# A change to a kernel

A Trainium2 kernel in Tile for eight cores. Each change is traced through the code before it is run; then its result is given, and at the end why.

## The inputs

From the reference program:

~~~python
kernel_name = 'mk_seq_preln_d2_jaxref_r8_3d6d4e'
~~~

The reference program's inputs, by name, type and shape, before any split over the cores:

~~~text
L0_attn_x: bfloat16 [1, 2048, 128]
L0_attn_w_qkv: bfloat16 [384, 128]
L0_attn_w_proj: bfloat16 [128, 128]
L0_attn_q_norm_w: bfloat16 [8]
L0_attn_k_norm_w: bfloat16 [8]
L0_ffn_w_freq_real: bfloat16 [128, 128]
L0_ffn_w_freq_imag: bfloat16 [128, 128]
L0_ffn_bias: bfloat16 [128]
L1_attn_Wq: bfloat16 [128, 128]
L1_attn_bq: bfloat16 [128]
L1_attn_Wk: bfloat16 [128, 128]
L1_attn_bk: bfloat16 [128]
L1_attn_Wv: bfloat16 [128, 128]
L1_attn_bv: bfloat16 [128]
L1_attn_Wo: bfloat16 [128, 128]
L1_attn_bo: bfloat16 [128]
L1_attn_stdp: bfloat16 [16]
L1_ffn_Wq: bfloat16 [128, 2560]
L1_ffn_Wkv: bfloat16 [128, 5120]
L1_ffn_Ws: bfloat16 [128, 40]
L1_ffn_Wd: bfloat16 [128, 40]
L1_ffn_Wo: bfloat16 [64, 640]
~~~

## The kernel

This version passes the check below. Parts that the changes do not touch are left out, as marked.

~~~python
import numpy as np
import ml_dtypes
import concourse.bass as bass
from concourse import mybir
from concourse.ap import AP
F32 = mybir.dt.float32
BF = mybir.dt.bfloat16
F16 = mybir.dt.float16
FR = mybir.dt.float32r
ALU = mybir.AluOpType
ACTF = mybir.ActivationFunctionType
AX = mybir.AxisListType
GROUPS = [list(range(8))]
NEG = -30000.0
LO_SUM = 1e-30
HI_SUM = 1e25
I32 = mybir.dt.int32
CORE = ("core_a", "core_b", "hbm")
def input_shard_spec():
    return {
        "L1_ffn_Wq": (None, CORE),
    }
def bc(ap, shape):
    return ap.to_broadcast(list(shape))
def fast_path(tc, nc, ins, out):
    V, S, G, T, SP = nc.vector, nc.scalar, nc.gpsimd, nc.tensor, nc.sync
    PE_ONLY = {mybir.EngineType.PE}
# ... lines 28 to 58 left out
    with tc.sbuf_pool(name="cp", bufs=1) as cp, tc.sbuf_pool(name="wk", bufs=2) as wk:
        xs = cp.tile([128, 16, 128], BF, name="xs")
# ... lines 61 to 63 left out
        w3 = cp.tile([48, 128], BF, name="w3")
        cst = cp.tile([128, 514], BF, name="cst")
        perm = cp.tile([48, 112], F32, name="perm")
        cs_sb = cp.tile([128, 16, 16], F32, name="cs_sb")
        qkw = cp.tile([128, 2, 8], BF, name="qkw")
        wcol = cp.tile([48, 1], BF, name="wcol")
# ... lines 70 to 83 left out
        dft = cp.tile([128, 768], F32, name="dft")
        SP.dma_start(out=dft[:], in_=dft_d[:])
        sq = {}
        for nm in ["L0_ffn_w_freq_real", "L0_ffn_w_freq_imag", "L0_attn_w_proj", "L1_attn_Wo"]:
            sq[nm] = cp.tile([128, 128], BF, name=nm)
            SP.dma_start(out=sq[nm][:], in_=ins[nm][:, :])
        kvqw = cp.tile([128, 3, 128], BF, name="kvqw")
        for i, nm in enumerate(["L1_attn_Wk", "L1_attn_Wv", "L1_attn_Wq"]):
            SP.dma_start(out=kvqw[:, i, :], in_=ins[nm][:, :])
        bia = cp.tile([128, 5, 128], BF, name="bia")
        for i, nm in enumerate(["L0_ffn_bias", "L1_attn_bk", "L1_attn_bv", "L1_attn_bq", "L1_attn_bo"]):
            SP.dma_start(out=bia[:, i, :], in_=ins[nm].partition_broadcast(128))
        stdb = cp.tile([128, 1], BF, name="stdb")
        std = ins["L1_attn_stdp"]
        SP.dma_start(out=stdb[:], in_=AP(std.tensor, 0, [[1, 16], [0, 8], [1, 1]]))
        xo = cp.tile([128, 2, 128], BF, name="xo")
        SP.dma_start(out=xo[:], in_=x[0][bass.ds(pid * 256, 256), :].rearrange("(a p) d -> p a d", a=2))
        wcf = cp.tile([128, 960], BF, name="wcf")
# ... lines 102 to 105 left out
        wgb = cp.tile([128, 80], BF, name="wgb")
        SP.dma_start(out=wgb[:, 0:40], in_=ins["L1_ffn_Wd"][:, :])
        SP.dma_start(out=wgb[:, 40:80], in_=ins["L1_ffn_Ws"][:, :])
        wos = cp.tile([128, 3, 128], BF, name="wos")
        G.memset(wos[:], 0.0)
        wo5 = ins["L1_ffn_Wo"].rearrange("d (e m) -> d e m", e=5)
        SP.dma_start(out=wos[0:64, :, :], in_=wo5[:, 0:5:2, :])
        SP.dma_start(out=wos[64:128, 0:2, :], in_=wo5[:, 1:4:2, :])
        ident = cst[:, 0:128]
        keep = cst[:, 128:256]
        maskq = cst[:, 256:384]
        blkm = dft[:, 256:384]
        identf = dft[:, 384:512]
        QT = cp.tile([128, 2048], F16, name="QT")
        KT = cp.tile([128, 2048], F16, name="KT")
        sgq = cp.tile([128, 16, 2, 64], F16, name="sgq")
        sgk = cp.tile([128, 16, 2, 64], F16, name="sgk")
        va = cp.tile([128, 4096], FR, name="va")
        va4 = va[:].rearrange("p (t h f) -> p t h f", t=16, h=2)
        mc = cp.tile([128, 128], F16, name="mc")
        oh2 = [cp.tile([81, 512], F32, name=f"oh{i}") for i in range(2)]
        G.memset(va[:].bitcast(F32), 0.0)
        G.memset(va4[:, :, :, 8:9].bitcast(F32), 1.0)
        V.memset(sgq[:], 0.0)
        V.memset(sgk[:], 0.0)
        V.memset(sgk[:, :, :, 32:33], 1.0)
        KQ = cp.tile([128, 16, 2, 128], BF, name="KQ")
        SP.dma_start(out=KQ[64:128].rearrange("p t a f -> p (t a f)"), in_=zero_d[:])
        G.memset(mc[:], 0.0)
        ident16 = cp.tile([128, 128], F16, name="ident16")[:]
        V.tensor_copy(ident16, ident)
        epsc = cp.tile([128, 3], F32, name="epsc")
        G.memset(epsc[:, 0:1], 1e-5)
        G.memset(epsc[:, 1:2], 1e-6)
        G.memset(epsc[:, 2:3], 1.0)
        wpT = cp.tile([128, 128], F32, name="wpT")
        woT = cp.tile([128, 128], F32, name="woT")
        kvqT = cp.tile([128, 384], F32, name="kvqT")
        Mf = cp.tile([128, 128], F32, name="Mf")
        wg = cp.tile([128, 80], F32, name="wg")
        wgc = cp.tile([128, 80], F32, name="wgc")
        Os = cp.tile([128, 8, 16, 2], F32, name="Os")
        recs = cp.tile([128, 48], F32, name="recs")
        with tc.psum_pool(name="psA", bufs=1) as ps, tc.manual_schedule(engines=PE_ONLY):
            def xtile(dtype=F32):
                return ps.tile([128, 1024 if dtype == F32 else 2048], dtype, name="X", tag="X", bufs=2)
            def misc(dtype=F32):
                turn[0] += 1
                return ps.tile([128, 512 if dtype == F32 else 1024], dtype, name="Z", tag=f"acc{turn[0] % 4}", bufs=1)
            turn = [3]
            zer = cp.tile([128, 272], BF, name="zer")
            G.memset(zer[:], 0.0)
            wm = cp.tile([48, 1], F32, name="wm")
            wc = cp.tile([48, 128], F32, name="wc")
            wcw = cp.tile([48, 128], F32, name="wcw")
            def weights_T():
                pw = misc()
                T.matmul(pw[:, 0:32], wc[:], perm[:, 0:32], start=True, stop=True)
                T.matmul(pw[:, 32:96], wcw[0:32, :], perm[0:32, 32:96], start=True, stop=True)
                T.matmul(pw[:, 96:112], wc[:], perm[:, 96:112], start=True, stop=True)
                V.tensor_copy(wcT[:, 0, :], pw[:, 0:112])
                V.tensor_tensor(wcT[:, 1, :], pw[:, 0:112], wcT[:, 0, :], ALU.subtract)
            wcT = cp.tile([128, 2, 112], F16, name="wcT")
            xT = cp.tile([128, 2048], BF, name="xT")
            uus = cp.tile([128, 4, 5, 4], F32, name="uus")
            ees = cp.tile([128, 4, 4], F32, name="ees")
            rst = cp.tile([128, 16], F32, name="rst")
            def prep_x(c):
                pt = xtile(BF)
                for i in range(4):
                    T.transpose(pt[:, i * 128:(i + 1) * 128], xs[:, 4 * c + i, :], ident)
                S.copy(xT[:, c * 512:(c + 1) * 512], pt[:, 0:512])
                st = wk.tile([128, 4, 6], F32, name="st")
                mv = wk.tile([128, 4, 2], F32, name="mv")
                for i in range(4):
                    V.bn_stats(st[:, i, :], xs[:, 4 * c + i, :])
                    V.bn_aggr(mv[:, i, :], st[:, i, :])
                V.tensor_scalar(uus[:, c, 4, :], mv[:, :, 1], 1e-5, None, ALU.add)
                V.tensor_scalar(ees[:, c, :], mv[:, :, 1], 1e-5, 1e-6, ALU.add, ALU.mult)
            def prep_z(c, tag=None):
                z = misc() if tag is None else ps.tile([128, 512], F32, name="Z", tag=tag, bufs=1)
                zv = z[:, 0:448].rearrange("p (t f) -> p t f", t=4)
                for i in range(4):
                    tok = xT[:, (4 * c + i) * 128:(4 * c + i + 1) * 128]
                    for k in range(2):
                        T.matmul(zv[:, i, :], tok, wcT[:, k, :], start=(k == 0), stop=(k == 1))
                sqv = wk.tile([128, 4, 32], F32, name="sqv")
                S.activation(sqv[:], zv[:, :, 0:32], ACTF.Square)
                ss = wk.tile([128, 4, 4], F32, name="ss")
                V.tensor_reduce(ss[:], sqv[:].rearrange("p t (g d) -> p t g d", d=8), AX.X, ALU.add)
                ee = ees[:, c, :]
                uu = uus[:, c]
                V.scalar_tensor_tensor(uu[:, 0:4, :], ss[:], 0.125, bc(ee.unsqueeze(2), [128, 4, 4]), ALU.mult, ALU.add)
                S.activation(uu, uu, ACTF.Ln)
                rr = wk.tile([128, 5, 4], F32, name="rr")
                S.activation(rr[:], uu, ACTF.Exp, scale=-0.5)
                m1 = wk.tile([128, 4, 4, 8], F32, name="m1")
                m2 = wk.tile([128, 4, 4, 8], F32, name="m2")
                csl = cs_sb[:, 4 * c:4 * c + 4, :].unsqueeze(2)
                V.tensor_tensor(m1[:], zv[:, :, 32:64].rearrange("p t (g d) -> p t g d", d=8),
                                bc(csl[:, :, :, 0:8], [128, 4, 4, 8]), ALU.mult)
                V.tensor_tensor(m2[:], zv[:, :, 64:96].rearrange("p t (g d) -> p t g d", d=8),
                                bc(csl[:, :, :, 8:16], [128, 4, 4, 8]), ALU.mult)
                V.tensor_tensor(m1[:], m1[:], m2[:], ALU.add)
                for sgx, g0, hi, lo in ((sgq, 0, slice(0, 32, 16), slice(8, 32, 16)), (sgk, 2, slice(0, 16, 8), slice(16, 32, 8))):
                    dst = sgx[:, 4 * c:4 * c + 4].rearrange("p t g f -> p (t g) f")
                    nb = 0 if hi.step == 16 else 1
                    src = wk.tile([128, 4, 2, 8], F32, name=f"src{nb}")
                    V.tensor_tensor(src[:], m1[:, :, g0:g0 + 2, :], bc(rr[:, 0:4, g0:g0 + 2].unsqueeze(3), [128, 4, 2, 8]), ALU.mult)
                    sv = bc(src[:].rearrange("p t g d -> p (t g) d").unsqueeze(2), [128, 8, 2, 8])
                    if nb == 0:
                        dh = dst[:, :, 0:32].rearrange("p n (r l d) -> p n r l d", r=2, l=2)[:, :, :, 0, :]
                        dl = dst[:, :, 0:32].rearrange("p n (r l d) -> p n r l d", r=2, l=2)[:, :, :, 1, :]
                    else:
                        dh = dst[:, :, 0:16].rearrange("p n (r d) -> p n r d", r=2)
                        dl = dst[:, :, 16:32].rearrange("p n (r d) -> p n r d", r=2)
                    V.tensor_copy(dh, sv)
                    V.tensor_tensor(dl, sv, dh, ALU.subtract)
                vf = wk.tile([128, 4, 2, 8], F32, name="vf")
                V.tensor_tensor(vf[:], zv[:, :, 96:112].rearrange("p t (h d) -> p t h d", h=2),
                                bc(rr[:, 4, :].unsqueeze(2).unsqueeze(3), [128, 4, 2, 8]), ALU.mult)
                G.tensor_copy(va4[:, 4 * c:4 * c + 4, :, 0:8], vf[:])
                G.tensor_tensor(va4[:, 4 * c:4 * c + 4, :, 9:17], vf[:], va4[:, 4 * c:4 * c + 4, :, 0:8], ALU.subtract)
            def prep_t(c):
                pt2 = xtile(F16)
                for i in range(4):
                    T.transpose(pt2[:, i * 128:(i + 1) * 128], sgq[:, 4 * c + i].rearrange("p g f -> p (g f)"), ident16)
                    T.transpose(pt2[:, 1024 + i * 128:1152 + i * 128], sgk[:, 4 * c + i].rearrange("p g f -> p (g f)"), ident16)
                cc = slice(c * 512, (c + 1) * 512)
                V.tensor_copy(QT[:, cc], pt2[:, 0:512])
                if c == 0:
                    S.copy(KT[:, cc], pt2[:, 1024:1536])
                else:
                    V.tensor_copy(KT[:, cc], pt2[:, 1024:1536])
            sg1 = cp.tile([128, 1], F32, name="sg1")
            wr = cp.tile([128, 3, 128], F32, name="wr")
            uv = cp.tile([128, 2, 128], F32, name="uv")
            kvqf = cp.tile([128, 3, 128], F32, name="kvqf")
            kvqm = cp.tile([128, 3], F32, name="kvqm")
            Cc, Sc, C0 = dft[:, 0:128], dft[:, 128:256], dft[:, 512:640]
            def sideP():
                G.tensor_copy(wr[:, 0, :], sq["L0_ffn_w_freq_real"][:])
                G.tensor_copy(wr[:, 1, :], sq["L0_ffn_w_freq_imag"][:])
                G.tensor_scalar(wr[:, 2, :], wr[:, 0, :], -1.0, None, ALU.mult)
                G.tensor_copy(wg[:], wgb[:])
            def side0():
                G.tensor_copy(sg1[:], stdb[:])
                S.activation(sg1[:], sg1[:], ACTF.Exp, scale=-1.0)
                G.tensor_scalar(sg1[:], sg1[:], 1.0, None, ALU.add)
                V.reciprocal(sg1[:], sg1[:])
                for i in range(3):
                    S.activation(kvqf[:, i, :], kvqw[:, i, :], ACTF.Copy, accum_out=kvqm[:, i:i + 1])
                G.tensor_scalar(kvqm[:], kvqm[:], 1.0 / 128, None, ALU.mult)
                G.tensor_tensor(kvqf[:], kvqw[:], bc(kvqm[:].unsqueeze(2), [128, 3, 128]), ALU.subtract)
            side_tag = [None]
            def sidet(dtype=F32):
                if side_tag[0] is None:
                    return misc(dtype)
                return ps.tile([128, 512 if dtype == F32 else 1024], dtype, name="sd", tag=side_tag[0], bufs=1)
            def tr_w(dst, src, scale=None):
                pt = sidet(BF if src.dtype == BF else F32)
                T.transpose(pt[:, 0:128], src, ident if src.dtype == BF else identf)
                if scale is None:
                    V.tensor_copy(dst, pt[:, 0:128])
                else:
                    V.tensor_scalar(dst, pt[:, 0:128], scale, None, ALU.mult)
            def side1():
                pu = sidet()
                T.matmul(pu[:, 0:128], wr[:, 0, :], C0, start=True, stop=False)
                T.matmul(pu[:, 0:128], wr[:, 1, :], Sc, start=False, stop=True)
                T.matmul(pu[:, 128:256], wr[:, 1, :], C0, start=True, stop=False)
                T.matmul(pu[:, 128:256], wr[:, 2, :], Sc, start=False, stop=True)
                S.copy(uv[:, 0, :], pu[:, 0:128])
                S.activation(uv[:, 1, :], pu[:, 128:256], ACTF.Copy, scale=-1.0)
            def side2():
                pm = sidet()
                T.matmul(pm[:, 0:128], uv[:, 0, :], Cc, start=True, stop=False)
                T.matmul(pm[:, 0:128], uv[:, 1, :], Sc, start=False, stop=True)
                S.activation(Mf[:], pm[:, 0:128], ACTF.Copy, scale=1.0 / 128)
            def side3():
                pg = sidet()
                T.matmul(pg[:, 0:80], dft[:, 640:768], wg[:], start=True, stop=True)
                S.copy(wgc[:], pg[:, 0:80])
            sides = [lambda: tr_w(wpT[:], sq["L0_attn_w_proj"][:]), side1, side3, side2,
                     lambda: tr_w(kvqT[:, 0:128], kvqf[:, 0, :]),
                     lambda: tr_w(kvqT[:, 128:256], kvqf[:, 1, :]),
                     lambda: tr_w(kvqT[:, 256:384], kvqf[:, 2, :]),
                     lambda: tr_w(woT[:], sq["L1_attn_Wo"][:], sg1[:])]
            prep_x(0)
            V.reduce_sum(wm[:], w3[:], axis=AX.X)
            V.tensor_scalar(wm[:], wm[:], 1.0 / 128, None, ALU.mult)
            V.tensor_scalar(wc[:], w3[:], wm[:], None, ALU.subtract)
            V.tensor_scalar(wcw[0:32, :], wc[0:32, :], wcol[0:32, :], None, ALU.mult)
            prep_x(1)
            weights_T()
            qkm = cp.tile([128, 4], F32, name="qkm")
            V.tensor_reduce(qkm[:, 0:2], qkw[:], AX.X, ALU.max, apply_absolute_value=True)
            V.tensor_scalar(qkm[:, 2:3], qkm[:, 0:1], qkm[:, 1:2], -0.6 * 8.0 ** 0.5, ALU.mult, ALU.mult)
            V.tensor_copy(sgq[:, 1:16, :, 32], bc(qkm[:, 2:3].unsqueeze(1), [128, 15, 2]))
            def warm(n):
                pw_ = xtile()
                for _ in range(n):
                    T.matmul(pw_[:, 0:384], ident, cst[:, 0:384], start=True, stop=True)
            prep_z(0)
            sideP()
            wt = misc()
            def warm2(n):
                for _ in range(n):
                    T.matmul(wt[:, 0:384], ident, cst[:, 0:384], start=True, stop=True)
            warm2(5)
            prep_t(0)
            warm2(3)
            def first_rows():
                pm0 = xtile()
                for h in range(2):
                    T.matmul(pm0[:, h * 512:h * 512 + 128], QT[64 * h:64 * h + 64, 0:128], KT[64 * h:64 * h + 64, 0:128], start=True, stop=True)
                for h in range(2):
                    T.matmul(pm0[:, h * 512:h * 512 + 128], ident, maskq, start=False, stop=True, skip_group_check=True)
                V.tensor_reduce(mc[:, 32:97:64], pm0[:].rearrange("p (h k) -> p h k", h=2)[:, :, 0:128], AX.X, ALU.max, negate=True)
            def first_rows2():
                pt0 = misc(F16)
                T.transpose(pt0[:, 0:128], mc[:], ident16)
                V.tensor_copy(QT[32:33, 0:128], pt0[32:33, 0:128])
                V.tensor_copy(QT[96:97, 0:128], pt0[96:97, 0:128])
            accs_ = []
            def score(c, grp):
                p = xtile()
                W = 0
                for (j, off, q0, w) in grp:
                    for h in range(2):
                        hs = slice(64 * h, 64 * h + 64)
                        T.matmul(p[:, h * 512 + off:h * 512 + off + w], KT[hs, j * 128:(j + 1) * 128],
                                 QT[hs, c * 512 + q0:c * 512 + q0 + w], start=True, stop=True)
                    if j == 0 and c == 0:
                        for h in range(2):
                            T.matmul(p[:, h * 512:h * 512 + 128], ident, cst[:, 384:512], start=False, stop=True, skip_group_check=True)
                    W = max(W, off + w)
                P = wk.tile([128, 2, 512], FR, name="P", bufs=6)
                S.activation(P[:, :, 0:W], p[:].rearrange("p (h f) -> p h f", h=2)[:, :, 0:W], ACTF.Exp)
                for (j, off, q0, w) in grp:
                    if j >= 4 * c and j > 0:
                        V.scalar_tensor_tensor(P[:, :, off:off + 128], P[:, :, off:off + 128], 3e38,
                                               bc(keep.unsqueeze(1), [128, 2, 128]), ALU.min, ALU.mult)
                return P
            def values(c, grp, P):
                for (j, off, q0, w) in grp:
                    if j == 0:
                        accs_[:] = [ps.tile([128, 512], F32, name="acc", tag=f"acc{2 * (c % 2) + k}", bufs=1) for k in range(2)]
                    for h in range(2):
                        for half in range(2):
                            ks = slice(64 * half, 64 * half + 64)
                            v0 = (2 * j + h) * 128 - 64 * h
                            T.matmul(accs_[half][:, q0:q0 + w], va[ks, v0:v0 + 128], P[ks, h, off:off + w],
                                     start=(j == 0 and h == 0), stop=True, skip_group_check=True)
            def gather_heads(c):
                oh = oh2[c % 2]
                for hh in ((slice(0, 512),) if c < 3 else (slice(0, 256), slice(256, 512))):
                    if c == 3:
                        S.copy(oh[:, hh], accs_[0][0:81, hh])
                    else:
                        V.tensor_copy(oh[:, hh], accs_[0][0:81, hh])
                    V.tensor_tensor(oh[:, hh], oh[:, hh], accs_[1][0:81, hh], ALU.add)
                if c == 3:
                    warm(3)
                st = {}
                def part(k):
                    if k == 0:
                        st["po"] = ps.tile([128, 512], F32, name="po", tag=f"acc{2 * (c % 2)}", bufs=1)
                    po = st["po"]
                    for t_ in (2 * k, 2 * k + 1):
                        T.transpose(po[:, t_ * 81:t_ * 81 + 81], oh[:, t_ * 128:(t_ + 1) * 128], identf[0:81, 0:81])
                    if k == 1:
                        pov = po[:, 0:324].rearrange("p (t f) -> p t f", t=4)
                        rv = recs[:, 8 * c:8 * c + 8].rearrange("p (t h) -> p t h", t=4)
                        V.reciprocal(rv, pov[:, :, 8:73:64])
                        hl = wk.tile([128, 4, 2, 8], F32, name="hl")
                        for h in range(2):
                            S.copy(hl[:, :, h], pov[:, :, 64 * h + 9:64 * h + 17])
                            V.tensor_tensor(hl[:, :, h], hl[:, :, h], pov[:, :, 64 * h:64 * h + 8], ALU.add)
                        for a in range(2):
                            V.tensor_tensor(Os[:, 2 * c:2 * c + 2, :, a].rearrange("p s (h d) -> p s h d", h=2),
                                            hl[:, a::2], bc(rv[:, a::2].unsqueeze(3), [128, 2, 2, 8]), ALU.mult)
                return [lambda: part(0), lambda: part(1)]
            seq = []
            for c in range(4):
                gl = [[(j, 0, 0, 512)] for j in range(4 * c + 1)]
                gl.append([(4 * c + 1, 0, 128, 384), (4 * c + 3, 384, 384, 128)])
                gl.append([(4 * c + 2, 0, 256, 256)])
                for k, grp in enumerate(gl):
                    seq.append((c, grp, k == len(gl) - 1))
            hooks = {1: [lambda: prep_t(1)], 2: [lambda: prep_z(2, "acc3")], 4: [lambda: prep_x(3)], 6: [lambda: prep_t(2)],
                     7: [side0], 9: [lambda: prep_z(3, "acc1")], 14: [lambda: prep_t(3)]}
            first_rows()
            warm2(1)
            sides[0]()
            prep_z(1)
            first_rows2()
            warm2(1)
            prep_x(2)
            pend, folds = [], []
            for k_, f_, t_ in ((8, sides[1], "acc0"), (15, sides[3], "acc3"), (17, sides[2], "acc3"), (19, sides[4], "acc3"),
                               (25, sides[5], "acc1"), (27, sides[6], "acc1"), (29, sides[7], "acc1")):
                hooks.setdefault(k_, []).append(lambda f_=f_, t_=t_: (side_tag.__setitem__(0, t_), f_()))
            def retire():
                c, grp, last, P = pend.pop(0)
                values(c, grp, P)
                if last:
                    f = gather_heads(c)
                    folds.append([3, f[0]])
                    folds.append([4, f[1]])
            for k, (c, grp, last) in enumerate(seq):
                pend.append((c, grp, last, score(c, grp)))
                busy = False
                for f in hooks.pop(k, []):
                    f()
                    busy = True
                for f in folds:
                    f[0] -= 1
                while folds and folds[0][0] <= 0:
                    folds.pop(0)[1]()
                    busy = True
                for _ in range(2):
                    if len(pend) > (4 if busy else 2):
                        retire()
            while pend:
                retire()
            for f in folds:
                f[1]()
        with tc.psum_pool(name="psR", bufs=1) as ps, tc.manual_schedule(engines=PE_ONLY):
            def atile(dtype=F32):
                return ps.tile([128, 512 if dtype == F32 else 1024], dtype, name="A", tag="A", bufs=6)
            def warm(src, n):
                pw_ = ps.tile([128, 512], F32, name="W", tag="W", bufs=1)
                for _ in range(n):
                    T.matmul(pw_[:, 0:128], identf, src, start=True, stop=True)
            OR0 = cp.tile([128, 8, 32], F32, name="OR0")
            with tc.collective(replica_groups=GROUPS, shared_outs=[OR0[:]], sems=1) as cc:
                nn = cc.remote_dma_broadcast_einops(OR0[:], Os[:].rearrange("p s f a -> p (s f a)"), remote_sem=cc.sems[0], rearrange="R p (S f) -> S p R f")
                cc.wait_inc(cc.sems[0], nn, acquire=[OR0[:]])
            warm(Os[:, 0:4].rearrange("p s f a -> p (s f a)"), 3)
            def stats(src):
                st = wk.tile([128, 2, 6], F32, name="lst")
                mv = wk.tile([128, 2, 2], F32, name="lmv")
                rs = wk.tile([128, 2], F32, name="lrs", bufs=4)
                for a in range(2):
                    V.bn_stats(st[:, a, :], src[:, a, :])
                    V.bn_aggr(mv[:, a, :], st[:, a, :])
                S.activation(rs[:], mv[:, :, 1], ACTF.Ln, bias=epsc[:, 0:1])
                S.activation(rs[:], rs[:], ACTF.Exp, scale=-0.5)
                return mv, rs
            def rowsT(src, nm, dst=None):
                pt = atile()
                for a in range(2):
                    T.transpose(pt[:, a * 128:(a + 1) * 128], src[:, a, :], identf)
                xT_ = cp.tile([128, 256], F32, name=nm)
                S.copy(xT_[:], pt[:, 0:256])
                return xT_
            pa = atile()
            pav = pa[:, 0:256].rearrange("p (a d) -> p a d", a=2)
            ptO = atile()
            orf = OR0[:].rearrange("p r f -> p (r f)")
            for a in range(2):
                T.transpose(ptO[:, a * 128:(a + 1) * 128], orf[:, a::2], identf)
            oT = cp.tile([128, 256], F32, name="oT")
            S.copy(oT[:], ptO[:, 0:256])
            for a in range(2):
                T.matmul(pav[:, a, :], oT[:, a * 128:(a + 1) * 128], wpT[:], start=True, stop=True)
            x1 = cp.tile([128, 2, 128], F32, name="x1")
            V.tensor_tensor(x1[:], pav, xo[:], ALU.add)
            x1T = rowsT(x1, "x1T")
            warm(x1[:, 0, :], 3)
            _, r1 = stats(x1)
            x1b = cp.tile([128, 2, 128], F32, name="x1b")
            G.tensor_tensor(x1b[:], x1[:], bc(bia[:, 0:1, :], [128, 2, 128]), ALU.add)
            pa = atile()
            x2 = cp.tile([128, 2, 128], F32, name="x2")
            for a in range(2):
                T.matmul(pa[:, a * 128:(a + 1) * 128], x1T[:, a * 128:(a + 1) * 128], Mf[:], start=True, stop=True)
            for a in range(2):
                V.scalar_tensor_tensor(x2[:, a, :], pa[:, a * 128:(a + 1) * 128], r1[:, a:a + 1], x1b[:, a, :], ALU.mult, ALU.add)
            warm(x1T[:, 0:128], 3)
            x2T = rowsT(x2, "x2T")
            warm(x2[:, 0, :], 3)
            _, r2 = stats(x2)
            x2b = cp.tile([128, 2, 128], F32, name="x2b")
            G.tensor_tensor(x2b[:], x2[:], bc(bia[:, 4:5, :], [128, 2, 128]), ALU.add)
            pkv = atile()
            for a in range(2):
                T.matmul(pkv[:, a * 256:(a + 1) * 256], x2T[:, a * 128:(a + 1) * 128], kvqT[:, 0:256], start=True, stop=True)
            pq = atile()
            for a in range(2):
                T.matmul(pq[:, a * 128:(a + 1) * 128], x2T[:, a * 128:(a + 1) * 128], kvqT[:, 256:384], start=True, stop=True)
            kvu = cp.tile([128, 2, 257], F32, name="kvu")
            G.memset(kvu[:, :, 256:257], 1.0)
            for a in range(2):
                V.scalar_tensor_tensor(kvu[:, a, 0:256], pkv[:, a * 256:(a + 1) * 256], r2[:, a:a + 1],
                                       bia[:, 1:3, :].rearrange("p i d -> p (i d)"), ALU.mult, ALU.add)
            ke = cp.tile([128, 2, 128], F32, name="ke")
            S.activation(ke[:], kvu[:, :, 0:128], ACTF.Exp)
            kr = cp.tile([128, 2, 128], F32, name="kr")
            V.tensor_scalar(kr[:], kvu[:, :, 0:128], 0.0, None, ALU.max)
            kk = cp.tile([128, 2, 128], F32, name="kk")
            V.scalar_tensor_tensor(kk[:], ke[:], 1.0, kr[:], ALU.min, ALU.add)
            pkk = atile()
            for a in range(2):
                T.matmul(pkk[:, 0:129], kk[:, a, :], kvu[:, a, 128:257], start=(a == 0), stop=(a == 1))
            kvm = cp.tile([128, 128], F32, name="kvm")
            V.tensor_tensor(kvm[:], pkk[:, 0:128], blkm, ALU.mult)
            kvs = cp.tile([128, 9], F32, name="kvs")
            S.copy(kvs[:, 8:9], pkk[:, 128:129])
            V.tensor_reduce(kvs[:, 0:8], kvm[:].rearrange("p (h v) -> p v h", v=8), AX.X, ALU.add)
            kvr = cp.tile([128, 8, 9], F32, name="kvr")
            with tc.collective(replica_groups=GROUPS, shared_outs=[kvr[:]], sems=1) as cc:
                nn = cc.remote_dma_broadcast_einops(kvr[:], kvs[:], remote_sem=cc.sems[0], repeat="R p f -> S p R f")
                cc.wait_inc(cc.sems[0], nn, acquire=[kvr[:]])
            qu = cp.tile([128, 2, 128], F32, name="qu")
            for a in range(2):
                V.scalar_tensor_tensor(qu[:, a, :], pq[:, a * 128:(a + 1) * 128], r2[:, a:a + 1], bia[:, 3, :], ALU.mult, ALU.add)
            qe = cp.tile([128, 2, 128], F32, name="qe")
            S.activation(qe[:], qu[:], ACTF.Exp)
            qr = cp.tile([128, 2, 128], F32, name="qr")
            V.tensor_scalar(qr[:], qu[:], 0.0, None, ALU.max)
            q2r = cp.tile([128, 2, 128], F32, name="q2r")
            V.scalar_tensor_tensor(q2r[:], qe[:], 1.0, qr[:], ALU.min, ALU.add)
            q2 = rowsT(q2r, "q2T")
            warm(q2r[:, 0, :], 6)
            kva = cp.tile([128, 9], F32, name="kva")
            V.tensor_reduce(kva[:], kvr[:].rearrange("p r f -> p f r"), AX.X, ALU.add)
            kvb = cp.tile([128, 2, 128], F32, name="kvb")
# ... lines 535 to 541 left out
            dd = cp.tile([128, 256], F32, name="dd")
            S.activation(dd[:], pd[:, 0:256], ACTF.Ln, bias=epsc[:, 1:2])
            S.activation(dd[:], dd[:], ACTF.Exp, scale=-1.0)
            aT = cp.tile([128, 256], F32, name="aT")
# ... lines 546 to 549 left out
            x3 = cp.tile([128, 2, 128], F32, name="x3")
# ... lines 551 to 554 left out
            xh = cp.tile([128, 2, 128], BF, name="xh")
# ... lines 556 to 563 left out
            h3b = cp.tile([128, 256], BF, name="h3b")
            V.tensor_copy(h3b[:], pt[:, 0:256])
            XT = cp.tile([128, 8, 256], BF, name="XT")
# ... lines 567 to 570 left out
            sg = cp.tile([128, 32, 5], F32, name="sg")
            sgf = sg[:].rearrange("p g e -> p (g e)")
            nr3 = cp.tile([128, 2], F32, name="nr3")
            V.tensor_scalar(nr3[:], r3[:], -1.0, None, ALU.mult)
            sd = cp.tile([128, 32, 5], F32, name="sd_")
# ... lines 576 to 581 left out
            win = cp.tile([128, 32, 5], BF, name="win")
            for e in range(5):
                G.memset(win[:, :, e:e + 1], float(e))
            for d in range(1, 5):
                cmp_ = wk.tile([128, 32, 4], BF, name="cmp")
# ... lines 587 to 590 left out
            gs = cp.tile([128, 8, 2, 15], F32, name="gs")
            md = cp.tile([128, 2, 8, 5], BF, name="md")
# ... lines 593 to 598 left out
            GT = cp.tile([128, 8, 30], F32, name="GT")
# ... lines 600 to 603 left out
        W3 = cp.tile([128, 16, 66], BF, name="W3")
        G.memset(W3[:, :, 64:66], 1.0)
        xfin = out[0].rearrange("(r a p) d -> p r a d", r=8, a=2)
        with tc.psum_pool(name="psD", bufs=1) as ps:
            def misc(dtype=F32):
                return ps.tile([128, 512 if dtype == F32 else 1024], dtype, name="Z", tag="Z", bufs=1)
            g5s = {}
            def prep1(n, tt):
                G5 = wk.tile([128, 15, 64], BF, name="G5", bufs=4)
                g5s[tt] = G5
                for half, ns in ((0, 8), (1, 7)):
                    p = ps.tile([128, 512], F32, name="PJ", tag="PJ", bufs=2)
# ... lines 616 to 618 left out
                t1 = wk.tile([128, 2, 64], BF, name="t1", bufs=3)
                G.tensor_tensor(t1[:], G5[:, 10:12, :], G5[:, 12:14, :], ALU.add)
                t2 = wk.tile([128, 64], BF, name="t2", bufs=3)
                G.tensor_tensor(t2[:], t1[:, 0, :], t1[:, 1, :], ALU.add)
                G.tensor_tensor(W3[:, tt, 0:64], t2[:], G5[:, 14, :], ALU.add)
            def prep2(n, tt):
                o = misc()
                G5 = g5s.pop(tt)
                for e in range(5):
                    T.matmul(o[:, 0:128], G5[:, 2 * e:2 * e + 2, :].rearrange("p t d -> p (t d)"), ident, start=(e == 0), stop=(e == 4))
                S.copy(KQ[0:64, tt, 0, :], o[0:64, 0:128])
                S.copy(KQ[0:64, tt, 1, :], o[64:128, 0:128])
            accs = {}
            cnt = {}
            def e1(qc, j, st):
                hf, qq = qc // 2, qc % 2
                p = ps.tile([128, 512], F32, name="X", tag="X", bufs=3)
                tq = 8 * qq + hf
                T.matmul(p[:].rearrange("p (a f) -> p a f", a=4), KQ[:, j, 0, :], KQ[:, tq:tq + 7:2, 1, :], start=True, stop=True)
                st["P"] = wk.tile([128, 512], BF, name="PD", bufs=5)
                S.activation(st["P"][:], p[:], ACTF.Exp, scale=0.125)
            oS = [cp.tile([128, 8, 66], BF, name=f"oS{i}") for i in range(2)]
            G.memset(oS[0][:, :, 64:66], 1.0)
            ok = cp.tile([128, 2, 48], F32, name="ok")
            okm = cp.tile([128, 1], F32, name="okm")
            bad = cp.tile([1, 1], I32, name="bad")
            def e2(qc, j, st):
                hf, qq = qc // 2, qc % 2
                if qc not in accs:
                    accs[qc] = ps.tile([128, 4, 65], F32, name="acc", tag="acc", bufs=2)
# ... lines 649 to 654 left out
                if cnt[qc] == 16:
# ... lines 656 to 658 left out
                    if qq == 1:
                        return lambda: owner(hf)
            def owner(hf):
                if hf == 1:
# ... lines 663 to 666 left out
                OR = cp.tile([128, 8, 66], BF, name=f"OR{hf}")
# ... lines 668 to 670 left out
                om = cp.tile([128, 8, 6, 64], BF, name=f"om{hf}")
# ... lines 672 to 675 left out
                def fin1():
# ... lines 677 to 680 left out
                    omT = cp.tile([128, 3, 128], BF, name=f"omT{hf}")
                    V.tensor_copy(omT[:].rearrange("p b t -> p (b t)"), pt[:, 0:384])
                    def fin2():
# ... lines 684 to 686 left out
                        xf = cp.tile([128, 128], BF, name=f"xf{hf}")
                        V.tensor_tensor(xf[:], py[:, 0:128], x3[:, hf, :], ALU.add)
                        XF = cp.tile([128, 8, 128], BF, name=f"XF{hf}")
# ... lines 690 to 693 left out
                        if hf == 1:
                            okr = cp.tile([128, 2], BF, name="okr")
# ... lines 696 to 707 left out
            def emit_e():
                qc, j = queue.pop(0)
                st = {}
                e1(qc, j, st)
                clock[0] += 0.48
                pend.append((qc, j, st))
                drain(2)
                while later and later[0][0] <= clock[0]:
                    f = later.pop(0)[1]()
                    if f is not None:
                        later.append((clock[0] + 4.0, f))
            def drain(keep):
                while len(pend) > keep:
                    f = e2(*pend.pop(0))
                    if f is not None:
                        later.append((clock[0] + 1.0, f))
            prep1(0, tiles[0])
            prep1(1, tiles[1])
            pw_ = ps.tile([128, 512], F32, name="X", tag="X", bufs=3)
# ... lines 727 to 754 left out
def true_max_path(tc, nc, ins, out):
    V, S, G, T, SP = nc.vector, nc.scalar, nc.gpsimd, nc.tensor, nc.sync
# ... lines 757 to 774 left out
    with tc.sbuf_pool(name="cp", bufs=1) as cp, tc.sbuf_pool(name="wk", bufs=2) as wk, \
            tc.psum_pool(name="ps", bufs=2) as ps:
        def ptile(dtype=F32):
            return ps.tile([128, 1536 if dtype == F32 else 3072], dtype, name="S", tag="S", bufs=2)
        def atile(dtype=F32):
            return ps.tile([128, 512 if dtype == F32 else 1024], dtype, name="A", tag="A", bufs=2)
        xs = cp.tile([128, 16, 128], BF, name="xs")
        xv = x[0].rearrange("(t p) d -> p t d", p=128)
        w3 = cp.tile([48, 128], BF, name="w3")
        cst = cp.tile([128, 384], BF, name="cst")
# ... lines 785 to 789 left out
        cs_sb = cp.tile([128, 16, 8], F32, name="cs_sb")
        S.dma_start(out=cs_sb[:], in_=cs_d[:])
        qkw = cp.tile([128, 2, 8], BF, name="qkw")
# ... lines 793 to 796 left out
        dft = cp.tile([128, 384], F32, name="dft")
        SP.dma_start(out=dft[:], in_=dft_d[:])
        sq = {}
        for nm in ["L0_attn_w_proj", "L0_ffn_w_freq_real", "L0_ffn_w_freq_imag", "L1_attn_Wq", "L1_attn_Wk", "L1_attn_Wv", "L1_attn_Wo"]:
            sq[nm] = cp.tile([128, 128], BF, name=nm)
            SP.dma_start(out=sq[nm][:], in_=ins[nm][:, :])
        bia = cp.tile([128, 4, 128], BF, name="bia")
        for i, nm in enumerate(["L0_ffn_bias", "L1_attn_bk", "L1_attn_bv", "L1_attn_bo"]):
            SP.dma_start(out=bia[:, i, :], in_=ins[nm].partition_broadcast(128))
        bqs = cp.tile([128, 2], BF, name="bqs")
# ... lines 807 to 809 left out
        xo = cp.tile([128, 2, 128], BF, name="xo")
        SP.dma_start(out=xo[:], in_=x[0][bass.ds(pid * 256, 256), :].rearrange("(p a) d -> p a d", a=2))
        wcat = cp.tile([128, 3, 320], BF, name="wcat")
# ... lines 813 to 815 left out
        wgb = cp.tile([128, 80], BF, name="wgb")
        SP.dma_start(out=wgb[:, 0:40], in_=ins["L1_ffn_Wd"][:, :])
        SP.dma_start(out=wgb[:, 40:80], in_=ins["L1_ffn_Ws"][:, :])
        wg = cp.tile([128, 80], F32, name="wg")
        G.tensor_copy(wg[:], wgb[:])
        wos = cp.tile([128, 3, 128], BF, name="wos")
# ... lines 822 to 826 left out
        ident16 = cp.tile([128, 128], F16, name="ident16")[:]
        G.tensor_copy(ident16, ident)
        identf = cp.tile([128, 128], F32, name="identf")[:]
# ... lines 830 to 832 left out
        ones = cp.tile([128, 128], BF, name="ones")
        G.memset(ones[:], 1.0)
        QT = cp.tile([128, 2048], F16, name="QT")
        KT = [cp.tile([128, 2048], F16, name=f"KT{h}") for h in range(2)]
        stg = cp.tile([128, 16, 128], F16, name="stg")
        va = cp.tile([128, 16, 2, 20], BF, name="va")
# ... lines 839 to 842 left out
        def evac_transpose(dst, src, w=128):
            dt = src.dtype
            pt = atile(dt)
            T.transpose(pt[0:dst.shape[0], 0:w], src, (ident16 if dt == F16 else ident)[0:src.shape[0], 0:src.shape[0]])
            V.tensor_copy(dst, pt[0:dst.shape[0], 0:w])
        wm = cp.tile([48, 1], F32, name="wm")
        V.reduce_sum(wm[:], w3[:], axis=AX.X)
        V.tensor_scalar(wm[:], wm[:], 1.0 / 128, None, ALU.mult)
        wc = cp.tile([48, 128], F32, name="wc")
        V.tensor_scalar(wc[:], w3[:], wm[:], None, ALU.subtract)
        wch = cp.tile([48, 2, 128], F16, name="wch")
        V.tensor_copy(wch[:, 0, :], wc[:])
        V.tensor_tensor(wch[:, 1, :], wc[:], wch[:, 0, :], ALU.subtract)
        wcT = cp.tile([128, 2, 48], F16, name="wcT")
        for i in range(2):
            evac_transpose(wcT[:, i, :], wch[:, i, :], 48)
        TA = cp.tile([128, 16, 4, 8], F32, name="TA")
        TB = cp.tile([128, 16, 4, 8], F32, name="TB")
        wsc = cp.tile([128, 2, 8], F32, name="wsc")
        wng = cp.tile([128, 2, 8], F32, name="wng")
# ... lines 863 to 874 left out
        xT = cp.tile([128, 2048], BF, name="xT")
        ve = cp.tile([128, 16], F32, name="ve")
        rst = cp.tile([128, 16], F32, name="rst")
        for c in range(4):
# ... lines 879 to 888 left out
            st = wk.tile([128, 4, 6], F32, name="st")
            mv = wk.tile([128, 4, 2], F32, name="mv")
# ... lines 891 to 895 left out
            lnv = wk.tile([128, 4], F32, name="lnv")
            S.activation(lnv[:], cv, ACTF.Ln)
            S.activation(rst[:, 4 * c:4 * c + 4], lnv[:], ACTF.Exp, scale=-0.5)
            sqv = wk.tile([128, 4, 32], F32, name="sqv")
            S.activation(sqv[:], zv[:, :, 0:32], ACTF.Square)
            ss = wk.tile([128, 4, 4], F32, name="ss")
            V.tensor_reduce(ss[:], sqv[:].rearrange("p t (g d) -> p t g d", d=8), AX.X, ALU.add)
            ee = wk.tile([128, 4], F32, name="ee")
            V.tensor_scalar(ee[:], cv, 1e-6, None, ALU.mult)
            uu = wk.tile([128, 4, 4], F32, name="uu")
            V.scalar_tensor_tensor(uu[:], ss[:], 0.125, bc(ee[:].unsqueeze(2), [128, 4, 4]), ALU.mult, ALU.add)
            S.activation(uu[:], uu[:], ACTF.Ln)
            rr = wk.tile([128, 4, 4], F32, name="rr")
            S.activation(rr[:], uu[:], ACTF.Exp, scale=-0.5)
            qn = wk.tile([128, 4, 4, 8], F32, name="qn")
            V.tensor_tensor(qn[:], zv[:, :, 0:32].rearrange("p t (g d) -> p t g d", d=8),
                            bc(rr[:].unsqueeze(3), [128, 4, 4, 8]), ALU.mult)
            m1 = wk.tile([128, 4, 4, 8], F32, name="m1")
            m2 = wk.tile([128, 4, 4, 8], F32, name="m2")
# ... lines 915 to 920 left out
            lo = wk.tile([128, 4, 4, 8], F16, name="lo")
# ... lines 922 to 926 left out
            vf = wk.tile([128, 4, 2, 8], F32, name="vf")
# ... lines 928 to 939 left out
        for nm in ["L0_attn_w_proj", "L1_attn_Wq", "L1_attn_Wo"]:
            wT[nm] = cp.tile([128, 128], F32, name="t" + nm)
        wkvT = cp.tile([128, 256], F32, name="wkvT")
# ... lines 943 to 946 left out
        sgm = cp.tile([128, 2], F32, name="sgm")
        V.tensor_copy(sgm[:], bqs[:])
        sg1 = cp.tile([128, 1], F32, name="sg1")
# ... lines 950 to 955 left out
        wr = cp.tile([128, 3, 128], F32, name="wr")
# ... lines 957 to 960 left out
        uv = cp.tile([128, 2, 128], F32, name="uv")
# ... lines 962 to 971 left out
        Mf = cp.tile([128, 128], F32, name="Mf")
        V.tensor_scalar(Mf[:], pm[:, 0:128], 1.0 / 128, None, ALU.mult)
        ndA = [cp.tile([128, 16, 128], BF, name=f"ndA{h}") for h in range(2)]
        OT = cp.tile([16, 2048], F32, name="OT")
        def rowmax_diag(nd, nparts, pieces, scr):
            m = scr.tile([128, 4], F32, name="mx")
            for i, (kw, emit) in enumerate(pieces):
                p = ptile()
                emit(p)
                V.tensor_reduce(m[:, i:i + 1], p[:, 0:kw], AX.X, ALU.max)
            if len(pieces) > 1:
                V.tensor_reduce(m[:, 3:4], m[:, 0:len(pieces)], AX.X, ALU.max)
                mm = m[:, 3:4]
            else:
                mm = m[:, 0:1]
            V.tensor_scalar(nd, ident, mm, -1.0, ALU.mult, ALU.mult)
        for c in range(4):
# ... lines 989 to 995 left out
                        def emit(p, k0=k0, k1=k1, qsl=qsl, h=h, nk=nk):
                            for kk in range(k0, k1, 512):
                                ke = min(kk + 512, k1)
                                last = ke == nk
                                T.matmul(p[:, kk - k0:ke - k0], qsl, KT[h][:, kk:ke], start=True, stop=True)
                                if last:
                                    T.matmul(p[:, ke - 128 - k0:ke - k0], ident, maskq, start=False, stop=True, skip_group_check=True)
# ... lines 1003 to 1015 left out
            for g0 in range(0, len(banks), 3):
# ... lines 1017 to 1026 left out
                P = wk.tile([128, 1536], F16, name="P", bufs=3)
                W = 512 * len(grp)
# ... lines 1029 to 1036 left out
            rec = wk.tile([128, 2, 4, 1], F32, name="rec")
            V.reciprocal(rec[:], av[:, :, :, 8:9])
            O = wk.tile([128, 4, 2, 8], F32, name="O")
            O2 = wk.tile([128, 4, 2, 8], F32, name="O2")
# ... lines 1041 to 1047 left out
        OTall = cp.tile([128, 256], F32, name="OTall")
# ... lines 1049 to 1051 left out
        def layernorm_T(src, nm):
            st = wk.tile([128, 2, 6], F32, name="lst")
            mv = wk.tile([128, 2, 2], F32, name="lmv")
# ... lines 1055 to 1057 left out
            rs = wk.tile([128, 2], F32, name="lrs")
# ... lines 1059 to 1061 left out
            xh = wk.tile([128, 2, 128], F32, name="lxh")
# ... lines 1063 to 1067 left out
            xhT = cp.tile([128, 256], F32, name=nm)
# ... lines 1069 to 1073 left out
        x1 = cp.tile([128, 2, 128], F32, name="x1")
        V.tensor_tensor(x1[:], pa[:, 0:256].rearrange("p (a d) -> p a d", a=2), xo[:], ALU.add)
        x1b = cp.tile([128, 2, 128], F32, name="x1b")
# ... lines 1077 to 1081 left out
        x2 = cp.tile([128, 2, 128], F32, name="x2")
        V.tensor_tensor(x2[:], pa[:, 0:256].rearrange("p (a d) -> p a d", a=2), x1b[:], ALU.add)
        x2b = cp.tile([128, 2, 128], F32, name="x2b")
# ... lines 1085 to 1092 left out
        ku = cp.tile([128, 2, 128], F32, name="ku")
        V.tensor_tensor(ku[:], pkvv[:, :, 0:128], bc(bia[:, 1:2, :], [128, 2, 128]), ALU.add)
        ke = cp.tile([128, 2, 128], F32, name="ke")
        V.tensor_scalar(ke[:], ku[:], 0.0, None, ALU.min)
        S.activation(ke[:], ke[:], ACTF.Exp)
        kk = cp.tile([128, 2, 128], F32, name="kk")
        V.scalar_tensor_tensor(kk[:], ku[:], 0.0, ke[:], ALU.max, ALU.add)
        vv = cp.tile([128, 2, 129], F32, name="vv")
# ... lines 1101 to 1106 left out
        kvm = cp.tile([128, 128], F32, name="kvm")
        V.tensor_tensor(kvm[:], pkk[:, 0:128], blkm, ALU.mult)
        kvs = cp.tile([128, 9], F32, name="kvs")
        V.tensor_reduce(kvs[:, 0:8], kvm[:].rearrange("p (h v) -> p v h", v=8), AX.X, ALU.add)
        V.tensor_copy(kvs[:, 8:9], pkk[:, 128:129])
        kvr = cp.tile([128, 8, 9], F32, name="kvr")
# ... lines 1113 to 1115 left out
        qe = cp.tile([128, 256], F32, name="qe")
        V.tensor_scalar(qe[:], pq[:, 0:256], sgm[:, 0:1], 0.0, ALU.add, ALU.min)
        S.activation(qe[:], qe[:], ACTF.Exp)
        qr = cp.tile([128, 256], F32, name="qr")
        V.tensor_scalar(qr[:], pq[:, 0:256], sgm[:, 0:1], 0.0, ALU.add, ALU.max)
        q2 = cp.tile([128, 256], F32, name="q2")
        V.tensor_tensor(q2[:], qr[:], qe[:], ALU.add)
        kva = cp.tile([128, 9], F32, name="kva")
        V.tensor_reduce(kva[:], kvr[:].rearrange("p r f -> p f r"), AX.X, ALU.add)
        kvb = cp.tile([128, 2, 128], F32, name="kvb")
# ... lines 1126 to 1131 left out
        dd = cp.tile([128, 256], F32, name="dd")
        V.tensor_scalar(dd[:], pn[:, 256:512], 1e-6, None, ALU.add)
        V.reciprocal(dd[:], dd[:])
        aT = cp.tile([128, 256], F32, name="aT")
# ... lines 1136 to 1139 left out
        x3 = cp.tile([128, 2, 128], F32, name="x3")
        V.tensor_tensor(x3[:], pa[:, 0:256].rearrange("p (a d) -> p a d", a=2), x2b[:], ALU.add)
        h3 = layernorm_T(x3, "h3")
        h3b = cp.tile([128, 256], BF, name="h3b")
        S.copy(h3b[:], h3[:])
        XT = cp.tile([128, 8, 256], BF, name="XT")
# ... lines 1146 to 1153 left out
        sg = cp.tile([128, 32, 5], F32, name="sg")
# ... lines 1155 to 1157 left out
        win = cp.tile([128, 32, 5], F32, name="win")
        for e in range(5):
            G.memset(win[:, :, e:e + 1], float(e))
        for d in range(1, 5):
            cmp_ = wk.tile([128, 32, 4], F32, name="cmp")
# ... lines 1163 to 1166 left out
        gs = cp.tile([128, 8, 2, 3, 5], F32, name="gs")
# ... lines 1168 to 1173 left out
        GT = cp.tile([128, 8, 30], F32, name="GT")
# ... lines 1175 to 1178 left out
        KD = cp.tile([128, 2048], BF, name="KD")
        QD = cp.tile([128, 2048], BF, name="QD")
        vD = cp.tile([128, 16, 66], BF, name="vD")
        G.memset(vD[:, :, 64:66], 1.0)
        G5s = [cp.tile([128, 17, 64], BF, name=f"G5_{i}") for i in range(2)]
# ... lines 1184 to 1203 left out
        ndD = cp.tile([128, 16, 128], BF, name="ndD")
        YP = cp.tile([128, 16, 128], BF, name="YP")
        oms = [cp.tile([128, 4, 6, 64], BF, name=f"om{i}") for i in range(2)]
        for i in range(2):
            G.memset(oms[i][:], 0.0)
        for c in range(4):
# ... lines 1210 to 1213 left out
                    def emit(p, k0=k0, k1=k1, qsl=qsl):
                        for kk_ in range(k0, k1, 512):
                            T.matmul(p[:, kk_ - k0:kk_ - k0 + 512], qsl, KD[:, kk_:kk_ + 512], start=True, stop=True)
# ... lines 1217 to 1221 left out
            for g0 in range(0, 16, 3):
# ... lines 1223 to 1228 left out
                P = wk.tile([128, 1536], BF, name="P", bufs=3)
                W = 512 * len(js)
# ... lines 1231 to 1236 left out
            rec = wk.tile([128, 4, 1], F32, name="recd")
            V.reciprocal(rec[:], av[:, :, 64:65])
            md = wk.tile([128, 4, 5], F32, name="md")
# ... lines 1240 to 1243 left out
            for a in range(4):
# ... lines 1245 to 1247 left out
                omT = wk.tile([128, 3, 128], BF, name="omT")
# ... lines 1249 to 1253 left out
        YR = cp.tile([128, 8, 256], BF, name="YR")
# ... lines 1255 to 1257 left out
        py = atile()
        for r in range(8):
            T.matmul(py[:, 0:256], ident, YR[:, r, :], start=(r == 0), stop=(r == 7))
        xf = cp.tile([128, 256], BF, name="xf")
        V.tensor_tensor(xf[:], py[:, 0:256], x3[:].rearrange("p a d -> p (a d)"), ALU.add)
        XF = cp.tile([128, 8, 256], BF, name="XF")
# ... lines 1264 to 1267 left out
def kernel(tc, ins, outs):
    nc = tc.nc
    ins = {k: v[:] for k, v in ins.items()}
    flag = fast_path(tc, nc, ins, outs[0])
    with tc.If(flag > 0):
        true_max_path(tc, nc, ins, outs[0])
~~~

## The check

Each version is built for the chip and then run in the instruction-level simulator with its race detector on. The run must end, and the outputs must be finite and agree with the reference within bounds. A version can fail by a data race, a semaphore race, a deadlock, NaN or inf, wrong values, a read of memory that it has not written, or a refusal by the build. The simulator fills memory that was never written with NaN and refuses most reads of bytes that still belong to an earlier tile. Tile gives a tile its slot at its first write; tiles of one tag take their slots in the order in which the code first writes them, while other ready work may be reordered; a deadlock over slots is found when the kernel is built.

## Change 1, to the kernel above

~~~diff
--- before.py
+++ after.py
@@ -233,7 +233,7 @@
                     T.transpose(pt2[:, 1024 + i * 128:1152 + i * 128], sgk[:, 4 * c + i].rearrange("p g f -> p (g f)"), ident16)
                 cc = slice(c * 512, (c + 1) * 512)
                 V.tensor_copy(QT[:, cc], pt2[:, 0:512])
-                if c == 0:
+                if c < 2:
                     S.copy(KT[:, cc], pt2[:, 1024:1536])
                 else:
                     V.tensor_copy(KT[:, cc], pt2[:, 1024:1536])
@@ -307,6 +307,7 @@
                 for _ in range(n):
                     T.matmul(pw_[:, 0:384], ident, cst[:, 0:384], start=True, stop=True)
             prep_z(0)
+            prep_z(1)
             sideP()
             wt = misc()
             def warm2(n):
@@ -393,18 +394,16 @@
                 gl.append([(4 * c + 2, 0, 256, 256)])
                 for k, grp in enumerate(gl):
                     seq.append((c, grp, k == len(gl) - 1))
-            hooks = {1: [lambda: prep_t(1)], 2: [lambda: prep_z(2, "acc3")], 4: [lambda: prep_x(3)], 6: [lambda: prep_t(2)],
-                     7: [side0], 9: [lambda: prep_z(3, "acc1")], 14: [lambda: prep_t(3)]}
+            hooks = {1: [lambda: prep_z(2, "acc3")], 3: [lambda: prep_x(3)], 6: [lambda: prep_t(2)],
+                     7: [side0], 14: [lambda: prep_z(3, "acc3")], 18: [lambda: prep_t(3)]}
             first_rows()
-            warm2(1)
-            sides[0]()
-            prep_z(1)
+            prep_x(2)
+            prep_t(1)
             first_rows2()
             warm2(1)
-            prep_x(2)
             pend, folds = [], []
-            for k_, f_, t_ in ((8, sides[1], "acc0"), (15, sides[3], "acc3"), (17, sides[2], "acc3"), (19, sides[4], "acc3"),
-                               (25, sides[5], "acc1"), (27, sides[6], "acc1"), (29, sides[7], "acc1")):
+            for k_, f_, t_ in ((9, sides[1], "acc1"), (16, sides[3], "acc3"), (19, sides[2], "acc3"), (20, sides[0], "acc3"),
+                               (26, sides[4], "acc1"), (28, sides[5], "acc1"), (30, sides[6], "acc1"), (31, sides[7], "acc1")):
                 hooks.setdefault(k_, []).append(lambda f_=f_, t_=t_: (side_tag.__setitem__(0, t_), f_()))
             def retire():
                 c, grp, last, P = pend.pop(0)
~~~

### Trace

1. The diff, hunk by hunk.
 - `prep_t`: `if c == 0` becomes `if c < 2`. The KT copy of chunk 1 moves from VectorE to ScalarE, from `pt2[:, 1024:1536]` to `KT[:, 512:1024]`.
 - `prep_z(1)` now runs directly after `prep_z(0)`, before `sideP()` and `wt = misc()`. This changes the rotation over acc0..acc3.
 - Hooks: `prep_t(1)` leaves k=1. `prep_z(2)` moves 2 to 1, `prep_x(3)` 4 to 3, `prep_z(3)` 9/acc1 to 14/acc3, and `prep_t(3)` 14 to 18.
 - Preamble: `warm2(1)`, `sides[0]()` and `prep_z(1)` go after `first_rows()`. `prep_x(2)` and `prep_t(1)` come before `first_rows2()`.
 - Side list: new k values and tags (9 acc1; 16, 19, 20 acc3; 26, 28, 30, 31 acc1), with `sides[0]` at k=20.

2. KT copy on ScalarE. Is the operand legal, and is there a bank conflict with `V.tensor_copy(QT[:, cc], pt2[:, 0:512])`? The tile is 2048 F16, which is 4096 bytes or two banks. The QT half ends at byte 1024 in the first bank, and the KT half starts at element 1024, byte 2048, in the second bank. The Trainium skill says ScalarE may read PSUM in any dtype and that different banks do not collide. Destination and conversion keep their dtypes, so nothing is left open here.

3. Rotation of `misc()`. `turn = [3]`, incremented before use.
 - `weights_T`: turn 4, acc0.
 - `prep_z(0)`: turn 5, acc1.
 - `prep_z(1)`: turn 6, acc2.
 - `wt`: turn 7, acc3.
 - `first_rows2` `pt0`: turn 8, acc0.

 Is `wt` still written after another acc3 tile takes its one slot? `warm2(5)`, `warm2(3)` and the last `warm2(1)` all precede the k loop, and the first later acc3 tile is `prep_z(2, "acc3")` at k=1. `wt` has no reader, so its last accessor is a matmul ahead of that on the same queue. `pt0` in acc0 follows `weights_T`, whose readers are the two `wcT` writes. No tile is asked for while PE still owes its predecessor work.

4. Inputs of the moved `prep_z(1)`. It reads `xT[:, 512:1024]`, `uus[:, 1, 4, :]` and `ees[:, 1, :]`, all written by `prep_x(1)`, which stands before `weights_T()`. `wcT` is written in `weights_T`, also earlier. Its `wk` tiles have two slots per name, and `prep_z(0)` and `prep_z(1)` fill both. `prep_z(2)` waits only for readers in `prep_z(0)`, none of which needs a later PE instruction.

5. `prep_t(1)` ahead of `first_rows2`. It needs `sgq[:, 4:8]` and `sgk[:, 4:8]`. Column 32 of sgq is set by `V.tensor_copy(sgq[:, 1:16, :, 32], ...)` before `prep_z(0)`, and sgk column 32 is 1.0 from the memset. `prep_z` writes only columns 0:32. Could its QT write overlap the row patch? It writes columns 512:1024, while the patch writes rows 32 and 96 at columns 0:128. They are disjoint.

6. X slots (two). Order: `prep_t(0)`, `pm0`, `prep_x(2)`, `prep_t(1)`, score k=0. `prep_t(1)` waits for the `mc` reduce of `pm0`, which needs only matmuls already ahead on PE. Score k=0 waits for the ScalarE copy of `xT`. No cycle forms.

7. The loop. Groups: c=0 is k 0..2, c=1 is 3..9, c=2 is 10..20, c=3 is 21..35. Retires, with limit 4 when busy and 2 otherwise:
 - k=0: none. k=1: busy. k=2: retires 0, taking acc0 and acc1.
 - k=3: busy, none. k=4: retires 1 and 2; gather c=0; folds 3 and 4.
 - k=5: retires 3, taking acc2 and acc3. k=6: busy, length 3.
 - k=7: side0 and part(0), po in acc0. k=8: part(1); retires 4.
 - k=9: side1 in acc1; retires 5. k=10: retires 6, 7. k=11: retires 8, 9; gather c=1.
 - k=12: retires 10, taking acc0 and acc1. k=13: 11.
 - k=14: `prep_z(3)` in acc3, then part(0), po in acc2. k=15: part(1).
 - k=16: side2 in acc3; retires 12. k=17: 13, 14. k=18: `prep_t(3)`.
 - k=19: side3 in acc3; retires 15. k=20: `sides[0]` in acc3; retires 16.
 - k=21: 17, 18. k=22: 19, 20; gather c=2.
 - k=23: retires 21, taking acc2 and acc3. k=25: part(0), po in acc0. k=26: `sides[4]` in acc1 and part(1).
 - k=28, 30, 31: acc1.

8. Does a hook take a tag in the middle of an accumulation? This would stop PE forever, because the accumulators' later matmuls stand behind it.
 - acc3 belongs to c=1 from k=5 to the gather at k=11, and to c=3 from k=23. Hooks use acc3 at 1, 14, 16, 19 and 20, all outside both spans.
 - acc1 belongs to c=0 from 2 to 4 and c=2 from 12 to 22. Hooks use it at 9, 26, 28, 30 and 31, again outside.
 - po of c=0 in acc0 ends at k=8, before c=2 takes it at 12. po of c=1 in acc2 ends at 15, before 23. po of c=2 in acc0 starts at 25, after its gather.

 One of the tightest pairs is acc3 at k=20 against c=3 at k=23: three trips apart, and the `V.tensor_copy(dst, pt[:, 0:128])` reader depends on nothing later. The spans hold.

9. P slots: `bufs=6`. `pend` reaches 5 after its append (k=8, 9, 10, 16, 17, 19, 20, 21), so a fresh P never needs a slot whose reader stands behind it on PE.

10. Are scores ahead of their data? c=1 starts at k=3, with `prep_t(1)` before the loop. c=2 starts at k=10; `prep_z(2)` is at 1 and `prep_t(2)` at 6, with `prep_x(2)` in the preamble. c=3 starts at k=21; `prep_x(3)` is at 3, `prep_z(3)` at 14 and `prep_t(3)` at 18. For `va`, tiles j=8..11 are first used by groups from k=18 on and written at k=1; tiles j=12..15 by groups from k=33 on and written at k=14. Every producer precedes its reader in code, so Tile has the dependency.

11. Side order. `wr` is written by `sideP()` before the loop, side1 writes `uv` at 9, and side2 reads it at 16. side3 reads `wg` from `sideP`. `kvqf` and `sg1` come from side0 at k=7, before their first uses at 26 and 31. All eight entries of `sides` are listed: 1, 3, 2, 0, 4, 5, 6, 7. Is `wpT`, moved to k=20, still written before use? Its reader is the `pav` matmul in the psR section, afterwards. The tile in `tr_w` for a BF source is 1024 BF, 2048 bytes or one bank, equal to the other acc tiles.

12. Removed code. `warm2(1)` and the early `sides[0]()` carried no explicit waits. No SBUF or PSUM tile is added, so no space sum changes.

13. Weighing. No fault emerged. The riskiest new access is the acc3 sharing at k=14 to 20 between c=1's gather and c=3's accumulators. `if len(pend) > (4 if busy else 2)` closes it, placing c=1's last retire at k=11 and c=3's first at k=23. Slot behaviour in the unprinted parts does not bear on this section. The forecast is a pass.

Verdict before the run: it passes the check (chance of passing: 91 in 100).

### Result

The version passed the check.

## Why change 1 passed

A near version deadlocked:

~~~text
concourse.bass_interp.DeadlockException: Deadlock detected!
Tile sd_549 (needed by I-550, InstMatmult from kernel.py::274) is waiting for a slot of tag 'acc0' of pool 'psA' (bufs=1); all of that tag's slots are held by po_537.
If the tiles on a line above must be live at the same time, raise bufs= for their tag or give some of them another tag.
Core 0, ins I-551, InstMatmult from kernel.py::275 deadlocked waiting for instruction I-550, InstMatmult from kernel.py::274 to start in instruction I-551
Core 0, ins I-552, InstMatmult from kernel.py::276 deadlocked waiting for instruction I-551, InstMatmult from kernel.py::275 to start in instruction I-552
[cut]
~~~

From that version to this one:

~~~diff
--- before.py
+++ after.py
@@ -403,6 +403,6 @@
             warm2(1)
             pend, folds = [], []
-            for k_, f_, t_ in ((8, sides[1], "acc0"), (16, sides[3], "acc3"), (19, sides[2], "acc3"), (20, sides[0], "acc3"),
-                               (25, sides[4], "acc1"), (27, sides[5], "acc1"), (29, sides[6], "acc1"), (31, sides[7], "acc1")):
+            for k_, f_, t_ in ((9, sides[1], "acc1"), (16, sides[3], "acc3"), (19, sides[2], "acc3"), (20, sides[0], "acc3"),
+                               (26, sides[4], "acc1"), (28, sides[5], "acc1"), (30, sides[6], "acc1"), (31, sides[7], "acc1")):
                 hooks.setdefault(k_, []).append(lambda f_=f_, t_=t_: (side_tag.__setitem__(0, t_), f_()))
             def retire():
~~~

The place most easily broken is a side step asking for a one-slot tag while `po` is half filled. `gather_heads` splits its work: part(0) opens `po` (in `acc0` for chunks 0 and 2, in `acc2` for chunks 1 and 3) and does two transposes, and part(1) does the other two and the reads, one trip later. In the loop the hooks run before the folds.

Here chunk 0 is gathered at k=4, so part(0) falls at k=7 and part(1) at k=8, after that trip's hooks. The near version has `(8, sides[1], "acc0")`: its matmul needs `acc0`, held by `po` until part(1), and part(1)'s transposes stand behind that matmul on the tensor engine, kept in code order by `PE_ONLY`. The message says the same: tile `sd_549` waits for `acc0`, held by `po_537`; `sd` is the name that `sidet` gives its tile, and the near version's list hands `acc0` to side1 alone, so this is side1 at k=8.

`(9, sides[1], "acc1")` removes it: chunk 0's `acc1` was read in the gather at k=4, and chunk 2 takes it only at k=12.

The original kernel also had `(8, sides[1], "acc0")`. Its hooks put chunk 0's last retire at k=5, so part(0) ran at k=8 after the hook. The rule comes from the code and the message: on an engine kept in code order, as `PE_ONLY` keeps the tensor engine, a one-slot tag must not be requested ahead of its holder's own remaining instructions on that engine.

On a chip. No chip run of this version is shown, and a pass in the simulator leaves that open.

The trace in hindsight. Steps 7 and 8 decided it: the loop trace recounts correctly, with part(0) at k=7, part(1) at k=8, and side steps only on `acc1` and `acc3`. Step 8 asks only about "the middle of an accumulation"; the half-filled `po` is the same kind of open span, and its listed limits cover it. Step 9's "pend reaches 5 after its append (k=8, 9, 10, 16, 17, 19, 20, 21)" is incomplete: 27, 29, 31 and 32 also reach 5. The bound of five against `bufs=6` stands. The pass settles the slot orders of steps 3, 6 and 8 for the builder.

To carry over. When hooks are moved in a loop that defers work by trips, recount the trips at which each one-slot tile opens and closes, and check that no hook asks for its tag between, counting that hooks run before folds.
